# A change to a kernel

A Trainium2 kernel in Tile for eight cores. Each change is traced through the code before it is run; then its result is given, and at the end why.

## The inputs

From the reference program:

~~~python
kernel_name = 'mk_conv_seq_d2_conv_nchw192_r2_9e36c9'
~~~

The reference program's inputs, by name, type and shape, before any split over the cores:

~~~text
x: bfloat16 [8, 96, 64, 64]
L0_conv_plk_filter: bfloat16 [96, 1, 17, 17]
L0_conv_bn1_gamma: bfloat16 [96]
L0_conv_bn1_beta: bfloat16 [96]
L0_conv_bn1_mean: bfloat16 [96]
L0_conv_bn1_var: bfloat16 [96]
L0_conv_pw_weight: bfloat16 [96, 96]
L0_conv_bn2_gamma: bfloat16 [96]
L0_conv_bn2_beta: bfloat16 [96]
L0_conv_bn2_mean: bfloat16 [96]
L0_conv_bn2_var: bfloat16 [96]
L0_conv_se_w1: bfloat16 [32, 96]
L0_conv_se_b1: bfloat16 [32]
L0_conv_se_w2: bfloat16 [96, 32]
L0_conv_se_b2: bfloat16 [96]
L0_conv_gamma: bfloat16 [1]
L1_conv_ln_g: bfloat16 [96]
L1_conv_ln_b: bfloat16 [96]
L1_conv_W_in: bfloat16 [96, 384]
L1_conv_conv_w: bfloat16 [192, 4]
L1_conv_conv_b: bfloat16 [192]
L1_conv_W_xproj: bfloat16 [192, 38]
L1_conv_W_dt: bfloat16 [6, 192]
L1_conv_b_dt: bfloat16 [192]
L1_conv_A_log: bfloat16 [192, 16]
L1_conv_D: bfloat16 [192]
L1_conv_W_out: bfloat16 [192, 96]
~~~

## The kernel

This version passes the check below. Lines that stand in the diff are not repeated here, as marked.

~~~python
import numpy as np
import concourse.bass as bass
import concourse.tile as tile
from concourse import mybir
from concourse.kernels.custom_comms.mesh import (
    tile_mesh_allgather_device,
    tile_mesh_alltoall_device,
)
F32 = mybir.dt.float32
BF = mybir.dt.bfloat16
AF = mybir.ActivationFunctionType
ALU = mybir.AluOpType
GROUPS = [list(range(8))]
ALL = ("core_a", "core_b", "hbm")
def input_shard_spec():
    return {
        "L0_conv_plk_filter": (ALL, None, None, None),
        "L0_conv_bn1_gamma": (ALL,),
        "L0_conv_bn1_beta": (ALL,),
        "L0_conv_bn1_mean": (ALL,),
        "L0_conv_bn1_var": (ALL,),
    }
def rev(ap):
    a = [list(d) for d in ap.ap]
    st, n = a[-1]
    return bass.AP(ap.tensor, ap.offset + st * (n - 1), a[:-1] + [[-st, n]])
def raw(t, off, dims):
    a = t[:]
    return bass.AP(a.tensor, a.offset + off, dims)
def kernel(tc: tile.TileContext, ins: dict, outs: list) -> None:
    nc = tc.nc
    out = outs[0]
    pid = nc.partition_id()
    eye = np.eye(128, dtype=np.float32)
    flip = eye[::-1]
    cmat = np.zeros((128, 96), np.float32)
    cmat[0:96] = 96.0 * eye[0:96, 0:96] - 1.0
    consts = nc.inline_tensor(np.concatenate([eye, flip, np.tile(eye[:, 0:12], (1, 8)), cmat], 1), name="k_consts")
    x = ins["x"]
    g = lambda k: ins[k]
    KB = 1024
    with (
        tc.sbuf_pool(name="persist", bufs=1) as pp,
        tc.sbuf_pool(name="ov", bufs=1) as ov,
        tc.psum_pool(name="pg", bufs=1) as pg,
        tc.tile_pool(name="dram", bufs=1, space=bass.MemoryType.DRAM) as dp,
    ):
        O_D = (0, 16384)
        O_CR = 32768
        O_DA = 57344
        O_HH = O_DA + 5 * 4096
        O_HC = O_HH + 6144
        O_YB = O_HC + 6144
        O_MINE = O_YB + 4096
        O_TT = O_MINE + 2048
        O_DT = O_TT + 12288
        O_DTX = O_DT + 12288
# ... lines 58 to 63 stand in the diff
        bn1p = pp.tile([12, 4], BF, name="bn1p")
        for j, k in enumerate(("gamma", "beta", "mean", "var")):
            nc.gpsimd.dma_start(bn1p[:, j : j + 1], raw(g("L0_conv_bn1_" + k), 0, [[1, 12], [1, 1]]))
        cst = pp.tile([128, 448], F32, name="cst")
        nc.gpsimd.dma_start(cst[:], consts[:, :])
        cb = pp.tile([128, 352], BF, name="cb")
        ident = cb[:, 0:128]
        flipb = cb[:, 128:256]
        eps = pp.tile([96, 1], F32, name="eps")
        nc.vector.memset(eps[:], 1e-5)
        u = [pp.tile([128, 4096], BF, name=f"u{t}") for t in range(3)]
        z = [pp.tile([128, 4096], BF, name=f"z{t}") for t in range(2)]
        A = [pp.tile([128, 16], F32, name=f"A{t}") for t in range(2)]
        st = [pp.tile([128, 16], F32, name=f"st{t}") for t in range(3)]
        diagD = [pp.tile([128, 128], BF, name=f"diagD{t}") for t in range(2)]
        Wo = [pp.tile([128, 96], BF, name=f"Wo{t}") for t in range(3)]
        Fd = dp.tile([12 * 1152 + 128], BF, name="Fd")
        Cd = [dp.tile([16, 4096], BF, name=f"Cd{d}") for d in range(2)]
        Dd = [dp.tile([8 * 128 * 1024], BF, name=f"Dd{d}") for d in range(2)]
        def colload(dst, src, n, eng=None):
            (eng or nc.gpsimd).dma_start(dst, raw(src, 0, [[1, n], [1, 1]]))
        def bn_fold(p, name, n):
            s = pp.tile([n, 2], F32, name=name)
            r = pp.tile([n, 1], F32, name=name + "r")
            nc.scalar.activation(r[:], p[:, 3:4], AF.Ln, bias=eps[0:n, 0:1])
            nc.scalar.activation(r[:], r[:], AF.Exp, scale=-0.5)
            nc.vector.tensor_tensor(s[:, 0:1], p[:, 0:1], r[:], ALU.mult)
            nc.vector.tensor_tensor(r[:], p[:, 2:3], s[:, 0:1], ALU.mult)
            nc.vector.tensor_tensor(s[:, 1:2], p[:, 1:2], r[:], ALU.subtract)
            return s
        def nat(ap, jj):
            k, h = jj // 2, jj % 2
            return ap[:, k * 1024 : k * 1024 + 1024].rearrange("p (j h l) -> p h j l", h=2, l=64)[:, h]
        tri = (0, 1, 0)
        flip_flop = [0]
        def evac(o, i):
            flip_flop[0] ^= 1
            if flip_flop[0]:
                return nc.vector.tensor_copy(o, i)
            return nc.scalar.copy(o, i)
        def bank():
            return pg.tile([128, 512], F32, name="bank", bufs=8, offset=0)
        T = ov.tile([128, 108, 2, 64], BF, name="T", offset=0)
        xc = ov.tile([96, 4096], BF, name="xc", offset=27648)
        xbn = ov.tile([96, 4096], BF, name="xbn", offset=35840)
        xin = ov.tile([128, 12, 40, 8], BF, name="xin", offset=44032)
        Fs = ov.tile([12, 18, 64], BF, name="Fs", offset=51712)
        fl = ov.tile([12, 17, 17], BF, name="fl", offset=54016)
        zpad = ov.tile([12, 128], BF, name="zpad", offset=54656)
        ftail = ov.tile([12, 8], BF, name="ftail", offset=54912)
        send = ov.tile([128, 8, 12, 32], BF, name="send", offset=O_DA)
        recv = ov.tile([128, 8, 12, 32], BF, name="recv", offset=O_TT)
# ... lines 116 to 122 stand in the diff
        nc.vector.memset(Fs[:], 0.0)
        nc.sync.dma_start(raw(Fd, 12 * 1152, [[128, 1], [1, 128]]), zpad[0:1, :])
        with tc.high_priority():
            nc.vector.tensor_copy(Fs[:, 1:18, 55:64], fl[:, :, 0:9])
            nc.vector.tensor_copy(Fs[:].rearrange("c a b -> c (a b)")[:, 128:1152].rearrange("c (a b) -> c a b", b=64)[:, :, 0:8], fl[:, 0:16, 9:17])
            nc.vector.tensor_copy(ftail[:], fl[:, 16, 9:17])
            nc.sync.dma_start(raw(Fd, 0, [[1152, 12], [1, 1152]]), Fs[:].rearrange("c a b -> c (a b)"))
            nc.sync.dma_start(raw(Fd, 1152, [[1152, 12], [1, 8]]), ftail[:])
        for q in range(4):
            for b in range(2):
                lastT = nc.sync.dma_start(
                    T[b * 64 : b * 64 + 64, q * 27 : q * 27 + 27, :, :].rearrange("p m a w -> p (m a w)"),
                    raw(Fd, b * 64 + q * 27 * 128, [[1, 64], [1, 27 * 128]]),
                )
            for b in range(2):
                for e in range(2):
                    p0 = b * 64 + e * 32
                    nc.vector.memset(T[p0 : p0 + 32, q * 27 : q * 27 + 27, :, e * 56 : e * 56 + 8], 0.0)
        nc.vector.tensor_copy(cb[:, 0:256], cst[:, 0:256])
        nc.vector.tensor_copy(cb[:, 256:352], cst[:, 352:448])
        bn1f = bn_fold(bn1p, "bn1f", 12)
        ps = bank()
        nc.tensor.matmul(ps[0:96, 0:2], cst[0:12, 256:352], bn1f[:], start=True, stop=True)
        bn1s = pp.tile([96, 2], F32, name="bn1s")
        nc.vector.tensor_copy(bn1s[:], ps[0:96, 0:2])
        nc.vector.memset(xin[:, :, 0:4, :], 0.0)
        nc.vector.memset(xin[:, :, 36:40, :], 0.0)
        for h in range(4):
            sl = slice(h * 1024, h * 1024 + 1024)
            nc.vector.tensor_scalar(xbn[:, sl], xc[:, sl], bn1s[:, 0:1], bn1s[:, 1:2], ALU.mult, ALU.add)
        for i4 in range(8):
            ps = bank()
            for ii in range(4):
                i = i4 * 4 + ii
                nc.tensor.matmul(
                    ps[:, ii * 96 : ii * 96 + 96], xbn[:, i * 128 : i * 128 + 128], cb[0:96, 0:96], start=True, stop=True
                )
            evac(
                xin[:, :, 4 + i4 * 4 : 8 + i4 * 4, :].rearrange("p c i n -> p i c n"),
                ps[:, 0:384].rearrange("p (i n c) -> p i c n", c=12, n=8),
            )
        bn2p = pp.tile([96, 4], BF, name="bn2p")
        for j, k in enumerate(("gamma", "beta", "mean", "var")):
            colload(bn2p[:, j : j + 1], g("L0_conv_bn2_" + k), 96)
        bn2s = bn_fold(bn2p, "bn2s", 96)
        for c in range(12):
            ps = bank()
            for m in range(9):
                nc.tensor.matmul(
                    ps[:, 0:256],
                    T[:, c * 9 + m, :, :].rearrange("p a w -> p (a w)"),
                    xin[:, c, m : m + 32, :].rearrange("p i n -> p (i n)"),
                    start=(m == 0),
                    stop=(m == 8),
                )
            evac(
                send[:, :, c, :].rearrange("p n i -> p i n"),
                ps[:, 0:256].rearrange("p (i n) -> p i n", n=8),
            )
            if c in (5, 11):
                cs0, cs1 = {5: (0, 6), 11: (6, 12)}[c]
                tile_mesh_alltoall_device(
                    tc,
                    recv[:, :, cs0:cs1, :].rearrange("p r c i -> p r (c i)"),
                    send[:, :, cs0:cs1, :].rearrange("p r c i -> p r (c i)"),
# ... lines 188 to 198 stand in the diff
        nc.gpsimd.dma_start(misc[:, 2:3], raw(g("L0_conv_gamma"), 0, [[0, 96], [1, 1]]))
# ... lines 200 to 208 stand in the diff
            colload(vec[0][:, j : j + 1], g(k), 128)
            for r in range(2):
                nc.gpsimd.dma_start(vec[1][r * 64 : r * 64 + 64, j : j + 1], raw(g(k), 128, [[1, 64], [1, 1]]))
        al = [pp.tile([128, 16], BF, name=f"al{t}") for t in range(2)]
        nc.gpsimd.dma_start(al[0][:], raw(g("L1_conv_A_log"), 0, [[16, 128], [1, 16]]))
        Wxl = [pp.tile([128, 38], BF, name=f"Wxl{t}") for t in range(2)]
        nc.gpsimd.dma_start(Wxl[0][:], raw(g("L1_conv_W_xproj"), 0, [[38, 128], [1, 38]]))
        nc.gpsimd.dma_start(Wo[0][:], raw(g("L1_conv_W_out"), 0, [[96, 128], [1, 96]]))
        for r in range(2):
            sl = slice(r * 64, r * 64 + 64)
            nc.gpsimd.dma_start(al[1][sl, :], raw(g("L1_conv_A_log"), 128 * 16, [[16, 64], [1, 16]]))
# ... lines 220 to 233 stand in the diff
        pwl = pp.tile([96, 96], BF, name="pwl")
        nc.gpsimd.dma_start(pwl[:], g("L0_conv_pw_weight")[:, :])
        w1l = pp.tile([32, 96], BF, name="w1l")
        nc.gpsimd.dma_start(w1l[:], g("L0_conv_se_w1")[:, :])
# ... lines 238 to 274 stand in the diff
        ps = bank()
        nc.tensor.matmul(ps[0:96, 0:96], pwl[:], cb[0:96, 0:96], start=True, stop=True)
        nc.tensor.matmul(ps[0:96, 128:160], w1l[:], cb[0:32, 0:32], start=True, stop=True)
        nc.tensor.matmul(ps[0:32, 256:352], w2l[:], cb[0:96, 0:96], start=True, stop=True)
        nc.vector.tensor_copy(pwT[:], ps[0:96, 0:96])
# ... lines 280 to 299 stand in the diff
                hg[:, i4 * 512 : i4 * 512 + 512],
                ps[0:96, :],
                AF.Gelu,
                bias=bn2s[:, 1:2],
# ... lines 304 to 309 stand in the diff
        nc.vector.tensor_scalar_mul(pmb[:], pm[:], 1.0 / 4096)
        ps = bank()
        nc.tensor.matmul(ps[0:32, 0:1], w1T[:], pmb[:], start=True, stop=True)
        a1 = pp.tile([32, 1], BF, name="a1")
        nc.scalar.activation(a1[:], ps[0:32, 0:1], AF.Relu, bias=miscf[0:32, 0:1])
        ps = bank()
        nc.tensor.matmul(ps[0:96, 0:1], w2T[:], a1[:], start=True, stop=True)
        ag = pp.tile([96, 1], F32, name="ag")
        nc.scalar.activation(ag[:], ps[0:96, 0:1], AF.Tanh, bias=miscf[:, 1:2], scale=0.5)
        nc.vector.tensor_scalar(ag[:], ag[:], 1.0, miscf[:, 2:3], ALU.add, ALU.mult)
# ... lines 320 to 357 stand in the diff
                for k in range(4):
                    nc.tensor.matmul(
                        ps[po : po + dn, :],
                        Wc[:, k, d0 : d0 + dn],
                        src[:, 1 + k + j * 512 : 1 + k + j * 512 + 512],
                        start=(k == 0),
                        stop=(k == 3),
                    )
        def z_mm(ps, zi, j):
            if zi == 0:
                nc.tensor.matmul(ps[:], Win[:, 192:320], xnf[:, 4 + j * 512 : 516 + j * 512], start=True, stop=True)
            else:
                for src, po in ((xnf, 0), (xnb, 64)):
                    nc.tensor.matmul(
                        ps[po : po + 64, :], Win[:, 320:384], src[:, 4 + j * 512 : 516 + j * 512], start=True, stop=True
                    )
        def blk(ap):
            return ap.rearrange("p (j l) -> p j l", l=64)
        def cnat(ap, h):
            return ap.rearrange("p (j h l) -> p h j l", h=2, l=64)[:, h]
        class Chunk:
            pass
        def chunk_tiles(k):
# ... lines 381 to 387 stand in the diff
        def xproj_mm(ps, k, h):
            for t in range(3):
                nc.tensor.matmul(ps[:], Wx2[:, t, :], nat(u[t], 2 * k + h), start=(t == 0), stop=(t == 2))
        def bt_mm(ps, k):
            for j in range(8):
                for t in range(3):
                    nc.tensor.matmul(
                        ps[:, j * 32 : j * 32 + 32],
                        u[t][:, (k * 8 + j) * 128 : (k * 8 + j) * 128 + 128],
                        WxB[:, t, :],
                        start=(t == 0),
                        stop=(t == 2),
                    )
        def diag_write(c, d):
            for h in range(2):
                nc.sync.dma_start(
                    raw(Dd[d], h * 64 * 1024, [[1040, 64], [128 * 1024, 8], [1, 16]]), c.BT[h * 64 : h * 64 + 64, :, d, :]
                )
        def c_write(c, k):
            for d in range(2):
                nc.sync.dma_start(Cd[d][:, k * 1024 : k * 1024 + 1024], c.dtr[64 * d + 6 : 64 * d + 22, :])
        def dt_mm(ps, c, t, h):
            nc.tensor.matmul(ps[:], WdF[:, t, :], c.dtr[:, h * 512 : h * 512 + 512], start=True, stop=True)
        def dtx_mul(c, k, t, h):
# ... lines 412 to 424 stand in the diff
            nc.sync.dma_start(
                Dt[:].rearrange("p j l s -> p j (l s)"), raw(Dd[d], 0, [[1024, 128], [128 * 1024, 8], [1, 1024]])
            )
            Dcur[d, k] = Dt
# ... lines 429 to 489 stand in the diff
                    mm(ps)
                    old = list(pend)
                    pend.clear()
                    pend.append(lambda: ev(ps))
# ... lines 494 to 513 stand in the diff
            def silu():
                flush()
                for t in range(3):
                    sl = u[t][:, k * 1024 : k * 1024 + 1024]
                    nc.scalar.activation(sl, sl, AF.Silu)
                for zi, kk in zl:
                    sl = z[zi][:, kk * 1024 : kk * 1024 + 1024]
                    nc.scalar.activation(sl, sl, AF.Silu)
                nc.scalar.preload_act_table_set("natural_log_exp_and_others")
            slots.append(silu)
            pair(lambda ps: bt_mm(ps, k), lambda ps: nc.scalar.copy(c.BT[:].rearrange("p a d s -> p (a d s)"), ps[:, 0:256]))
            for h in range(2):
                pair(lambda ps, h=h: xproj_mm(ps, k, h), lambda ps, h=h: nc.scalar.copy(c.dtr[:, h * 512 : h * 512 + 512], ps[:]))
            def wr():
                flush()
                diag_write(c, 0)
# ... lines 530 to 550 stand in the diff
            b0 = 4096 - n0 - 512
            ps = pg.tile([96, 512], F32, name="bgb", bufs=2, offset=12288)
            nc.tensor.matmul(ps[:], Wo[0][:], u[0][:, n0 : n0 + 512], start=True, stop=False)
            nc.tensor.matmul(ps[:], Wo[1][:], u[1][:, n0 : n0 + 512], start=False, stop=False)
            nc.tensor.matmul(ps[:], Wo[2][:], rev(u[1][:, b0 : b0 + 512]), start=False, stop=False)
            nc.tensor.matmul(ps[:], Wo[0][:], rev(u[2][:, b0 : b0 + 512]), start=False, stop=True)
            mine = ov.tile([96, 512], BF, name="mine", bufs=2, offset=O_MINE)
            nc.scalar.copy(mine[:], ps[:])
            every = ov.tile([96, 8, 512], BF, name="every", bufs=2, offset=O_XN)
            tile_mesh_allgather_device(tc, every[:], mine[:], "R p f -> S p R f", replica_groups=GROUPS)
            nc.sync.dma_start(out[:, :, :, :].rearrange("b c h w -> c b (h w)")[:, :, n0 : n0 + 512], every[:])
        units = []
        for k in range(4):
            for t in range(3):
                for h0, nh in ((0, 1), (1, 1)) if (k == 3 and t == 2) else ((0, 2),):
                    for s in range(16):
                        units.append((k, t, s, h0, nh))
        NU = len(units)
        dAs, bs, hs_, Crs, yp = {}, {}, {}, {}, {}
        def emit_exp(n):
            k, t, s, h0, nh = units[n]
            dA = ov.tile([128, 1024], F32, name="dA", bufs=5, offset=O_DA)
            nc.scalar.activation(
                dA[:, 0 : nh * 512], C[k].dt[t][:, h0 * 512 : (h0 + nh) * 512], AF.Exp, scale=A[tri[t]][:, s : s + 1]
            )
            dAs[n] = dA
# ... lines 577 to 582 stand in the diff
                for j in range(8):
# ... lines 584 to 590 stand in the diff
                            ds = slice(d * 64, d * 64 + 64)
                            nc.tensor.matmul(
                                bps[ds, i, ocol], C[k].dtxT[hs, j, 1, ds], Dcur[d, k][hs, j, :, s], start=True, stop=True
                            )
            bs[n] = bps
            if k < 3 and s == 15:
                if t == 1:
                    d_load(k + 1, 0)
                if t == 2:
                    d_load(k + 1, 1)
        def emit_cload(n):
            k, t, s, h0, nh = units[n]
            if s % 4:
                return
            w = nh * 512
            c0 = k * 1024 + h0 * 512
            Cr = ov.tile([128, 4, 1024], BF, name="Cr", bufs=3, offset=O_CR)
            for d, lo, n_ in (((t // 2, 0, 128),) if t != 1 else ((0, 0, 64), (1, 64, 64))):
                nc.sync.dma_start(Cr[lo : lo + n_, :, 0:w], raw(Cd[d], s * 4096 + c0, [[0, n_], [4096, 4], [1, w]]))
            for i in range(4):
                Crs[n + i] = Cr
        def emit_scan(n):
            k, t, s, h0, nh = units[n]
            w = nh * 512
            hh = ov.tile([128, 1024], BF, name="hh", bufs=3, offset=O_HH)
            nc.vector.tensor_tensor_scan(
                hh[:, 0:w],
                dAs.pop(n)[:, 0:w],
                bs.pop(n)[:].rearrange("p a b -> p (a b)")[:, 0:w],
                0.0 if k == 0 else st[t][:, s : s + 1],
                ALU.mult,
                ALU.add,
            )
            hs_[n] = hh
        def emit_state(n):
            k, t, s, h0, nh = units[n]
            if k < 3 or (nh == 1 and h0 == 0):
                nc.scalar.copy(st[t][:, s : s + 1], hs_[n][:, nh * 512 - 1 : nh * 512])
        def emit_c(n):
            k, t, s, h0, nh = units[n]
            w = nh * 512
            if s == 0 and h0 == 0:
                yp[k, t] = pg.tile([128, 2, 512], F32, name="yps", offset=8192)
            hC = ov.tile([128, 1024], BF, name="hC", bufs=3, offset=O_HC)
            nc.gpsimd.tensor_tensor(hC[:, 0:w], hs_[n][:, 0:w], Crs[n][:, s % 4, 0:w], ALU.mult)
            for i in range(nh):
                nc.tensor.matmul(
                    yp[k, t][:, h0 + i, :], ident, hC[:, i * 512 : i * 512 + 512], start=(s == 0 and h0 == 0), stop=(s == 15 and h0 == 1)
                )
        def finish(n):
            k, t, s, h0, nh = units[n]
            if s != 15:
                return
            yps = yp[k, t]
            c0 = k * 1024 + h0 * 512
            w = nh * 512
            if h0 == 0:
                for h in range(2):
                    nc.tensor.matmul(yps[:, h, :], diagD[tri[t]][:], nat(u[t], 2 * k + h), start=(h >= nh), stop=(h < nh))
            zz = z[tri[t]][:, c0 : c0 + w] if t < 2 else rev(z[0][:, 4096 - c0 - w : 4096 - c0])
            yb = ov.tile([128, 1024], BF, name="yb", bufs=2, offset=O_YB)
            nc.scalar.copy(yb[:, 0:w], yps[:].rearrange("p a b -> p (a b)")[:, h0 * 512 : h0 * 512 + w])
# ... lines 653 to 659 stand in the diff
        bg = []
        cnt = 0
        for n in range(NU):
            k, t, s, h0, nh = units[n]
            if t == 0 and s == 0:
                bg = background(k + 1) if k < 3 else []
                cnt = 0
            emit_cload(n)
            if n + LE < NU:
                emit_exp(n + LE)
            if n + 1 < NU:
                emit_b(n + 1)
            emit_scan(n)
            if n >= 1:
                emit_state(n - 1)
# ... lines 675 to 682 stand in the diff
~~~

## The check

Each version is built for the chip and then run in the instruction-level simulator with its race detector on. The run must end, and the outputs must be finite and agree with the reference within bounds. A version can fail by a data race, a semaphore race, a deadlock, NaN or inf, wrong values, a read of memory that it has not written, or a refusal by the build. The simulator fills memory that was never written with NaN and refuses most reads of bytes that still belong to an earlier tile. Tile gives a tile its slot at its first write; tiles of one tag take their slots in the order in which the code first writes them, while other ready work may be reordered; a deadlock over slots is found when the kernel is built.

## Change 1, to the kernel above

~~~diff
--- before.py
+++ after.py
@@ -58,6 +58,7 @@
         O_DTR = O_DTX + 6144
         O_BT = O_DTR + 4096
         O_XN = O_BT + 1024
+        O_X = O_XN + 16448
         msched = tc.manual_schedule(engines={mybir.EngineType.Activation})
         msched.__enter__()
         nc.scalar.preload_act_table_set("natural_log_exp_and_others")
@@ -116,7 +117,7 @@
         zt = ov.tile([128, 1024], BF, name="zt", offset=O_DTR)
         nc.sync.dma_start(fl[:], g("L0_conv_plk_filter")[:, :, :, :].rearrange("c o h w -> c (o h) w"))
         for n in range(8):
-            (nc.scalar, nc.sync)[n % 2].dma_start(
+            nc.scalar.dma_start(
                 xc[n * 12 : n * 12 + 12, :], x[n, bass.ds(pid * 12, 12), :, :].rearrange("c h w -> c (h w)")
             )
         nc.vector.memset(zpad[:], 0.0)
@@ -188,11 +189,11 @@
                     replica_groups=GROUPS,
                 )
         ones = pp.tile([96, 96], BF, name="ones")
-        nc.gpsimd.memset(ones[:], 1.0)
+        nc.vector.memset(ones[:], 1.0)
         eps96 = pp.tile([96, 1], F32, name="eps96")
-        nc.gpsimd.memset(eps96[:], 96.0 * 96.0 * 1e-5)
-        nc.gpsimd.memset(Wo[1][:], 0.0)
-        nc.gpsimd.memset(Wo[2][:], 0.0)
+        nc.vector.memset(eps96[:], 96.0 * 96.0 * 1e-5)
+        nc.vector.memset(Wo[1][:], 0.0)
+        nc.vector.memset(Wo[2][:], 0.0)
         misc = pp.tile([96, 5], BF, name="misc")
         colload(misc[0:32, 0:1], g("L0_conv_se_b1"), 32)
         colload(misc[:, 1:2], g("L0_conv_se_b2"), 96)
@@ -200,9 +201,9 @@
         colload(misc[:, 3:4], g("L1_conv_ln_g"), 96)
         colload(misc[:, 4:5], g("L1_conv_ln_b"), 96)
         miscf = pp.tile([96, 5], F32, name="miscf")
-        nc.gpsimd.tensor_copy(miscf[0:32, 0:1], misc[0:32, 0:1])
-        nc.gpsimd.tensor_copy(miscf[:, 1:5], misc[:, 1:5])
-        nc.gpsimd.tensor_scalar_mul(miscf[:, 1:3], miscf[:, 1:3], 0.5)
+        nc.vector.tensor_copy(miscf[0:32, 0:1], misc[0:32, 0:1])
+        nc.vector.tensor_copy(miscf[:, 1:5], misc[:, 1:5])
+        nc.vector.tensor_scalar_mul(miscf[:, 1:3], miscf[:, 1:3], 0.5)
         vec = [pp.tile([128, 3], BF, name=f"vec{t}") for t in range(2)]
         vecf = [pp.tile([128, 3], F32, name=f"vecf{t}") for t in range(2)]
         for j, k in enumerate(("L1_conv_conv_b", "L1_conv_b_dt", "L1_conv_D")):
@@ -220,14 +221,14 @@
             nc.gpsimd.dma_start(Wxl[1][sl, :], raw(g("L1_conv_W_xproj"), 128 * 38, [[38, 64], [1, 38]]))
             nc.gpsimd.dma_start(Wo[1 + r][sl, :], raw(g("L1_conv_W_out"), 128 * 96, [[96, 64], [1, 96]]))
         WdF = pp.tile([128, 3, 128], BF, name="WdF")
-        nc.gpsimd.memset(WdF[:], 0.0)
+        nc.vector.memset(WdF[:], 0.0)
         wd = g("L1_conv_W_dt")
         nc.gpsimd.dma_start(WdF[0:6, 0, :], wd[:, 0:128])
         nc.gpsimd.dma_start(WdF[64:70, 2, :], wd[:, 0:128])
         nc.gpsimd.dma_start(WdF[0:6, 1, 0:64], wd[:, 128:192])
         nc.gpsimd.dma_start(WdF[64:70, 1, 64:128], wd[:, 128:192])
         Win = pp.tile([128, 384], BF, name="Win")
-        nc.gpsimd.memset(Win[96:128, :], 0.0)
+        nc.vector.memset(Win[96:128, :], 0.0)
         nc.gpsimd.dma_start(Win[0:96, :], g("L1_conv_W_in")[:, :])
         cw = pp.tile([96, 768], BF, name="cw")
         nc.gpsimd.dma_start(cw[:], raw(g("L1_conv_conv_w"), 0, [[0, 96], [1, 768]]))
@@ -238,37 +239,39 @@
         w2l = pp.tile([96, 32], BF, name="w2l")
         nc.gpsimd.dma_start(w2l[:], g("L0_conv_se_w2")[:, :])
         Wc = pp.tile([128, 4, 192], BF, name="Wc")
-        nc.gpsimd.memset(Wc[96:128, :, :], 0.0)
+        nc.vector.memset(Wc[96:128, :, :], 0.0)
         cwv = cw[:].rearrange("p (d k) -> p k d", k=4)
         for k in range(4):
-            nc.gpsimd.tensor_tensor(Wc[0:96, k, :], Win[0:96, 0:192], cwv[:, k, :], ALU.mult)
+            nc.vector.tensor_tensor(Wc[0:96, k, :], Win[0:96, 0:192], cwv[:, k, :], ALU.mult)
         Wx2 = pp.tile([128, 3, 128], BF, name="Wx2")
         WxB = pp.tile([128, 3, 32], BF, name="WxB")
-        nc.gpsimd.memset(Wx2[:], 0.0)
-        nc.gpsimd.memset(WxB[:], 0.0)
+        nc.vector.memset(Wx2[:], 0.0)
+        nc.vector.memset(WxB[:], 0.0)
         for rows, t, wl, c, cB in (
             (slice(0, 128), 0, 0, 0, 0),
             (slice(0, 128), 2, 0, 64, 16),
             (slice(0, 64), 1, 1, 0, 0),
             (slice(64, 128), 1, 1, 64, 16),
         ):
-            nc.gpsimd.tensor_copy(Wx2[rows, t, c : c + 6], Wxl[wl][rows, 0:6])
-            nc.gpsimd.tensor_copy(Wx2[rows, t, c + 6 : c + 22], Wxl[wl][rows, 22:38])
-            nc.gpsimd.tensor_copy(WxB[rows, t, cB : cB + 16], Wxl[wl][rows, 6:22])
+            nc.vector.tensor_copy(Wx2[rows, t, c : c + 6], Wxl[wl][rows, 0:6])
+            nc.vector.tensor_copy(Wx2[rows, t, c + 6 : c + 22], Wxl[wl][rows, 22:38])
+            nc.vector.tensor_copy(WxB[rows, t, cB : cB + 16], Wxl[wl][rows, 6:22])
         for t in range(2):
-            nc.gpsimd.tensor_copy(vecf[t][:], vec[t][:])
-            nc.gpsimd.tensor_scalar_mul(diagD[t][:], ident, vecf[t][:, 2:3])
+            nc.vector.tensor_copy(vecf[t][:], vec[t][:])
+            nc.vector.tensor_scalar_mul(diagD[t][:], ident, vecf[t][:, 2:3])
+        msk = pp.tile([128, 64], BF, name="msk")
+        nc.vector.tensor_tensor(msk[:], ident[:, 0:64], ident[:, 64:128], ALU.add)
         xnf = ov.tile([128, 4100], BF, name="xnf", offset=O_XN)
         xnb = ov.tile([128, 4100], BF, name="xnb", offset=O_XN + 8224)
         for xn in (xnf, xnb):
-            nc.gpsimd.memset(xn[96:128, :], 0.0)
-            nc.gpsimd.memset(xn[0:96, 0:4], 0.0)
-        xr = ov.tile([96, 4096], BF, name="xr", offset=O_DA + 8192)
+            nc.vector.memset(xn[96:128, :], 0.0)
+            nc.vector.memset(xn[0:96, 0:4], 0.0)
+        xr = ov.tile([96, 4096], BF, name="xr", offset=O_X)
         with tc.issue_after(lastT.ins):
             nc.sync.dma_start(xr[:], x[bass.ds(pid, 1), :, :, :].rearrange("a c h w -> (a c) (h w)"))
         nc.scalar.preload_act_table(AF.Gelu)
         h1 = ov.tile([96, 4096], BF, name="h1", offset=0)
-        hg = ov.tile([96, 4096], BF, name="hg", offset=O_DA)
+        hg = ov.tile([96, 4096], BF, name="hg", offset=O_D[1])
         pwT = pp.tile([96, 96], BF, name="pwT")
         w1T = pp.tile([96, 32], BF, name="w1T")
         w2T = pp.tile([32, 96], BF, name="w2T")
@@ -280,20 +283,16 @@
         nc.vector.tensor_copy(w1T[:], ps[0:96, 128:160])
         nc.vector.tensor_copy(w2T[:], ps[0:32, 256:352])
         acc = pp.tile([96, 8], F32, name="acc")
-        for i4 in range(8):
+        msched.__exit__(None, None, None)
+        msched = tc.manual_schedule(engines={mybir.EngineType.Activation, mybir.EngineType.PE})
+        msched.__enter__()
+        def h1_part(i4):
             ps = bank()
             for ii in range(4):
                 i = i4 * 4 + ii
                 nc.tensor.matmul(ps[0:96, ii * 128 : ii * 128 + 128], recv[:, :, :, i].rearrange("p r c -> p (r c)"), flipb, start=True, stop=True)
-            first = nc.vector.tensor_copy(h1[:, i4 * 512 : i4 * 512 + 512], ps[0:96, :])
-            if i4 == 1:
-                with tc.issue_after(first.ins):
-                    nc.vector.memset(zt[:], 0.0)
-                for d in range(2):
-                    for e in range(2):
-                        nc.sync.dma_start(
-                            raw(Dd[d], e * 524288, [[4096, 128], [1024, 4], [1, 1024]]), raw(zt, 0, [[1024, 128], [0, 4], [1, 1024]])
-                        )
+            return nc.vector.tensor_copy(h1[:, i4 * 512 : i4 * 512 + 512], ps[0:96, :])
+        def pw_part(i4):
             ps = bank()
             nc.tensor.matmul(ps[0:96, :], pwT[:], h1[:, i4 * 512 : i4 * 512 + 512], start=True, stop=True)
             nc.scalar.activation(
@@ -304,6 +303,29 @@
                 scale=bn2s[:, 0:1],
                 accum_out=acc[:, i4 : i4 + 1],
             )
+        LAG = 2
+        for i4 in range(8 + LAG):
+            if i4 < 8:
+                first = h1_part(i4)
+            if i4 >= LAG:
+                pw_part(i4 - LAG)
+            if i4 == 1:
+                with tc.issue_after(first.ins):
+                    nc.vector.memset(zt[:], 0.0)
+                for d in range(2):
+                    for e in range(2):
+                        nc.sync.dma_start(
+                            raw(Dd[d], e * 524288, [[4096, 128], [1024, 4], [1, 1024]]), raw(zt, 0, [[1024, 128], [0, 4], [1, 1024]])
+                        )
+        cen = {}
+        def ln_pre(hf):
+            ps = bank()
+            nc.tensor.matmul(
+                ps[0:96, :], cb[0:96, 256:352], xr[:, hf * 512 : hf * 512 + 512], start=True, stop=False
+            )
+            cen[hf] = ps
+        for hf in (0, 7, 1, 6):
+            ln_pre(hf)
         pm = pp.tile([96, 1], F32, name="pm")
         nc.vector.reduce_sum(pm[:], acc[:], axis=mybir.AxisListType.X)
         pmb = pp.tile([96, 1], BF, name="pmb")
@@ -320,38 +342,31 @@
         nc.scalar.preload_act_table_set("natural_log_exp_and_others")
         cs = pp.tile([96, 96], BF, name="cs")
         nc.vector.tensor_scalar_mul(cs[:], cb[0:96, 256:352], ag[:, 0:1])
-        xm = {}
-        def ln_stats(q):
-            xm[q] = ov.tile([96, 1024], BF, name="xm", bufs=4, offset=O_DA + 16384)
-            lnv = ov.tile([96, 1024], F32, name="lnv", offset=O_DA + 24576)
-            sqs = []
-            for hf in range(2):
-                sl = slice(q * 1024 + hf * 512, q * 1024 + hf * 512 + 512)
-                ps = bank()
-                nc.tensor.matmul(ps[0:96, :], cb[0:96, 256:352], xr[:, sl], start=True, stop=False)
-                nc.tensor.matmul(ps[0:96, :], cs[:], hg[:, sl], start=False, stop=True)
-                nc.vector.tensor_copy(xm[q][:, hf * 512 : hf * 512 + 512], ps[0:96, :])
-                sq = ov.tile([96, 512], BF, name="sq", bufs=2, offset=O_DA + 32768)
-                nc.scalar.activation(sq[:], ps[0:96, :], AF.Square, scale=1.0 / 96)
-                ps2 = bank()
-                nc.tensor.matmul(ps2[0:96, :], ones[:], sq[:], start=True, stop=True)
-                sqs.append(ps2)
-            return lnv, sqs
-        def ln_apply(q, stats):
-            lnv, sqs = stats
-            rstd = ov.tile([96, 1024], BF, name="rstd", bufs=2, offset=O_DA + 28672)
-            for hf in range(2):
-                hs = slice(hf * 512, hf * 512 + 512)
-                nc.scalar.activation(lnv[:, hs], sqs[hf][0:96, :], AF.Ln, bias=eps96[:, 0:1], scale=96.0)
-                nc.scalar.activation(rstd[:, hs], lnv[:, hs], AF.Exp, scale=-0.5)
-                nc.vector.tensor_tensor(xm[q][:, hs], xm[q][:, hs], rstd[:, hs], ALU.mult)
-        def ln_f(q):
+        xm, sqd, lnv = {}, {}, {}
+        def ln_center(hf):
+            xm[hf] = ov.tile([96, 512], BF, name="xm", bufs=8, offset=O_D[1] + 8192)
+            nc.tensor.matmul(cen[hf][0:96, :], cs[:], hg[:, hf * 512 : hf * 512 + 512], start=False, stop=True)
+            nc.vector.tensor_copy(xm[hf][:], cen[hf][0:96, :])
+            sqd[hf] = ov.tile([96, 512], BF, name="sq", bufs=2, offset=O_CR + 22528)
+            nc.vector.tensor_tensor(sqd[hf][:], xm[hf][:], xm[hf][:], ALU.mult)
+        def ln_var(hf):
+            ps = bank()
+            nc.tensor.matmul(ps[0:96, :], ones[:], sqd[hf][:], start=True, stop=True)
+            return ps
+        def ln_ln(hf, src):
+            lnv[hf] = ov.tile([96, 512], F32, name="lnv", bufs=2, offset=O_CR + 16384)
+            nc.scalar.activation(lnv[hf][:], src, AF.Ln, bias=eps96[:, 0:1], scale=1.0 / 96)
+        def ln_apply(hf):
+            rstd = ov.tile([96, 512], BF, name="rstd", bufs=2, offset=O_CR + 20480)
+            nc.scalar.activation(rstd[:], lnv[hf][:], AF.Exp, scale=-0.5)
+            nc.vector.tensor_tensor(xm[hf][:], xm[hf][:], rstd[:], ALU.mult)
+        def ln_f(hf):
             nc.vector.tensor_scalar(
-                xnf[0:96, 4 + q * 1024 : 4 + q * 1024 + 1024], xm[q][:], miscf[:, 3:4], miscf[:, 4:5], ALU.mult, ALU.add
-            )
-        def ln_b(q):
-            o = 4 + 4096 - (q + 1) * 1024
-            nc.vector.tensor_scalar(xnb[0:96, o : o + 1024], rev(xm[q][:]), miscf[:, 3:4], miscf[:, 4:5], ALU.mult, ALU.add)
+                xnf[0:96, 4 + hf * 512 : 4 + hf * 512 + 512], xm[hf][:], miscf[:, 3:4], miscf[:, 4:5], ALU.mult, ALU.add
+            )
+        def ln_b(hf):
+            o = 4 + 4096 - (hf + 1) * 512
+            nc.vector.tensor_scalar(xnb[0:96, o : o + 512], rev(xm[hf][:]), miscf[:, 3:4], miscf[:, 4:5], ALU.mult, ALU.add)
         def inproj_mm(ps, t, j):
             parts = (((xnf, 0, 128, 0),), ((xnf, 128, 64, 0), (xnb, 128, 64, 64)), ((xnb, 0, 128, 0),))[t]
             for src, d0, dn, po in parts:
@@ -381,7 +396,8 @@
             c = Chunk()
             c.dtr = ov.tile([128, 1024], BF, name="dtr", bufs=2, offset=O_DTR)
             c.dt = [ov.tile([128, 1024], BF, name=f"dt{t}", bufs=2, offset=O_DT + t * 4096) for t in range(3)]
-            c.dtx = [ov.tile([128, 1024], BF, name=f"dtx{t}", offset=O_DTX + t * 2048) for t in range(3)]
+            if k == 0:
+                c.dtx = [ov.tile([128, 1024], BF, name=f"dtx{t}", offset=O_DTX + t * 2048) for t in range(3)]
             c.dtxT = ov.tile([128, 8, 3, 128], BF, name="dtxT", bufs=2, offset=O_TT)
             c.BT = ov.tile([128, 8, 2, 16], BF, name="BT", bufs=2, offset=O_BT)
             return c
@@ -412,13 +428,14 @@
             nc.vector.tensor_tensor(
                 cnat(c.dtx[t][:], h), blk(c.dt[t][:, h * 512 : h * 512 + 512]), nat(u[t], 2 * k + h), ALU.mult
             )
-        def tr_mm(ps, c, j):
-            for t in range(3):
-                nc.tensor.matmul(
-                    ps[:, t * 128 : t * 128 + 128], c.dtx[t][:, j * 128 : j * 128 + 128], ident, start=True, stop=True
-                )
-        def tr_out(c, j):
-            return c.dtxT[:, j, :, :].rearrange("p t d -> p (t d)")
+        def tr_mm(ps, c, t, e):
+            for j in range(4):
+                o = (e * 4 + j) * 128
+                nc.tensor.matmul(ps[:, j * 128 : j * 128 + 128], c.dtx[t][:, o : o + 128], ident, start=True, stop=True)
+        def tr_out(c, t, e):
+            return c.dtxT[:, e * 4 : e * 4 + 4, t, :]
+        def tr_in(ps):
+            return ps[:].rearrange("p (j d) -> p j d", d=128)
         Dcur = {}
         def d_load(k, d):
             Dt = ov.tile([128, 8, 64, 16], BF, name=f"D{d}", offset=O_D[d])
@@ -429,61 +446,76 @@
         for t in range(2):
             nc.scalar.activation(A[t][:], al[t][:], AF.Exp)
             nc.gpsimd.tensor_scalar_mul(A[t][:], A[t][:], -1.0)
-        s0 = ln_stats(0)
-        s3 = ln_stats(3)
-        ln_apply(0, s0)
-        ln_apply(3, s3)
-        ln_f(0)
-        ln_b(3)
         C = {0: chunk_tiles(0)}
         c = C[0]
-        for t in range(3):
-            for h in range(2):
+        four = (0, 7, 1, 6)
+        var = {}
+        for i, hf in enumerate(four):
+            ln_center(hf)
+            if i >= 1:
+                var[four[i - 1]] = ln_var(four[i - 1])
+        var[6] = ln_var(6)
+        for hf in four:
+            ln_ln(hf, var[hf][0:96, :])
+            ln_apply(hf)
+            (ln_f if hf < 2 else ln_b)(hf)
+        for h in range(2):
+            for t in (0, 2, 1):
                 ps = bank()
                 inproj_mm(ps, t, h)
                 nc.scalar.activation(nat(u[t], h), blk(ps[:]), AF.Silu, bias=vecf[tri[t]][:, 0:1])
-        ln_f(3)
-        ln_b(0)
-        ps = bank()
-        bt_mm(ps, 0)
-        nc.vector.tensor_copy(c.BT[:].rearrange("p a d s -> p (a d s)"), ps[:, 0:256])
+        nc.scalar.preload_act_table(AF.Softplus)
+        ps_bt = bank()
+        bt_mm(ps_bt, 0)
+        ps_x = [bank(), bank()]
+        for h in range(2):
+            xproj_mm(ps_x[h], 0, h)
+        nc.vector.tensor_copy(c.BT[:].rearrange("p a d s -> p (a d s)"), ps_bt[:, 0:256])
         diag_write(c, 0)
         diag_write(c, 1)
         for h in range(2):
-            ps = bank()
-            xproj_mm(ps, 0, h)
-            nc.vector.tensor_copy(c.dtr[:, h * 512 : h * 512 + 512], ps[:])
+            (nc.vector.tensor_copy, nc.scalar.copy)[h](c.dtr[:, h * 512 : h * 512 + 512], ps_x[h][:])
         c_write(c, 0)
         d_load(0, 0)
-        for zi, j in ((0, 0), (0, 1), (1, 0), (1, 1), (0, 6), (0, 7)):
-            ps = bank()
-            z_mm(ps, zi, j)
-            nc.scalar.activation(z[zi][:, j * 512 : j * 512 + 512], ps[:], AF.Silu)
-        for t in range(3):
+        Dq = ov.tile([128, 8, 64, 4], BF, name="Dq", offset=O_YB)
+        for eng, j0, j1 in ((nc.vector, 0, 5), (nc.gpsimd, 5, 8)):
+            n = j1 - j0
+            eng.tensor_tensor(
+                Dq[:, j0:j1],
+                c.BT[:, j0:j1, 0, 0:4].unsqueeze(2).to_broadcast([128, n, 64, 4]),
+                msk[:].unsqueeze(1).unsqueeze(3).to_broadcast([128, n, 64, 4]),
+                ALU.mult,
+            )
+        def soft_mm(t):
             for h in range(2):
                 ps = bank()
                 dt_mm(ps, c, t, h)
                 nc.scalar.activation(c.dt[t][:, h * 512 : h * 512 + 512], ps[:], AF.Softplus, bias=vecf[tri[t]][:, 1:2])
                 dtx_mul(c, 0, t, h)
+        def tr_part(t, engs):
+            for e in range(2):
+                ps = bank()
+                tr_mm(ps, c, t, e)
+                engs[e](tr_out(c, t, e), tr_in(ps))
+        for t in range(3):
+            soft_mm(t)
         nc.scalar.preload_act_table_set("natural_log_exp_and_others")
-        s1 = ln_stats(1)
-        s2 = ln_stats(2)
-        for j in range(8):
-            ps = bank()
-            tr_mm(ps, c, j)
-            nc.vector.tensor_copy(tr_out(c, j), ps[:, 0:384])
-        ln_apply(1, s1)
-        ln_apply(2, s2)
-        for q in (1, 2):
-            ln_f(q)
-            ln_b(q)
-        d_load(0, 1)
+        tr_part(0, (nc.vector.tensor_copy, nc.vector.tensor_copy))
+        later = (2, 3, 4, 5)
+        msched.__exit__(None, None, None)
+        msched = tc.manual_schedule(engines={mybir.EngineType.Activation})
+        msched.__enter__()
         def bg_bank():
             return pg.tile([128, 512], F32, name="bgb", bufs=2, offset=12288)
+        ZL = {1: ((0, 0), (1, 0), (0, 3)), 2: ((0, 1), (0, 2), (1, 1)), 3: ((1, 2), (1, 3))}
         def background(k):
             c = C[k] = chunk_tiles(k)
             slots = []
             pend = []
+            def flush():
+                for o in pend:
+                    o()
+                pend.clear()
             def pair(mm, ev):
                 def f():
                     ps = bg_bank()
@@ -494,20 +526,51 @@
                     for o in old:
                         o()
                 slots.append(f)
-            def flush():
-                for o in pend:
-                    o()
-                pend.clear()
             def upre(t, h):
                 def ev(ps):
                     nc.scalar.activation(nat(u[t], 2 * k + h), blk(ps[:]), AF.Identity, bias=vecf[tri[t]][:, 0:1])
                 pair(lambda ps: inproj_mm(ps, t, 2 * k + h), ev)
             def zpre(zi, j):
                 pair(lambda ps: z_mm(ps, zi, j), lambda ps: nc.scalar.copy(z[zi][:, j * 512 : j * 512 + 512], ps[:]))
+            if k == 1:
+                for t in (1, 2):
+                    for e in range(2):
+                        pair(
+                            lambda ps, t=t, e=e: tr_mm(ps, C[0], t, e),
+                            lambda ps, t=t, e=e: nc.scalar.copy(tr_out(C[0], t, e), tr_in(ps)),
+                        )
+                for hf in (2, 5, 3, 4):
+                    def cmm(ps, hf=hf):
+                        sl = slice(hf * 512, hf * 512 + 512)
+                        nc.tensor.matmul(ps[0:96, :], cb[0:96, 256:352], xr[:, sl], start=True, stop=False)
+                        nc.tensor.matmul(ps[0:96, :], cs[:], hg[:, sl], start=False, stop=True)
+                    def cev(ps, hf=hf):
+                        xm[hf] = ov.tile([96, 512], BF, name="xm", bufs=8, offset=O_D[1] + 8192)
+                        sqd[hf] = ov.tile([96, 512], BF, name="sq", bufs=2, offset=O_CR + 22528)
+                        nc.scalar.copy(xm[hf][:], ps[0:96, :])
+                        nc.scalar.activation(sqd[hf][:], ps[0:96, :], AF.Square)
+                    def vmm(ps, hf=hf):
+                        nc.tensor.matmul(ps[0:96, :], ones[:], sqd[hf][:], start=True, stop=True)
+                    def vev(ps, hf=hf):
+                        ln_ln(hf, ps[0:96, :])
+                        ln_apply(hf)
+                        ln_f(hf)
+                        ln_b(hf)
+                    pair(cmm, cev)
+                    slots.append(flush)
+                    pair(vmm, vev)
+                slots.append(flush)
+                def rest():
+                    for hf in (0, 1):
+                        ln_b(hf)
+                    for hf in (6, 7):
+                        ln_f(hf)
+                    d_load(0, 1)
+                slots.append(rest)
             for t in range(3):
                 for h in range(2):
                     upre(t, h)
-            zl = [(1, k)] + ([(0, k)] if k < 3 else [])
+            zl = ZL[k]
             for zi, kk in zl:
                 for h in range(2):
                     zpre(zi, 2 * kk + h)
@@ -530,21 +593,29 @@
                 diag_write(c, 1)
                 c_write(c, k)
             slots.append(wr)
+            pre = [
+                ov.tile([128, 1024], F32, name=f"pre{t}", offset=(O_X, O_X + 4096, O_DTX + 2048)[t]) for t in range(3)
+            ]
+            for t in range(3):
+                for h in range(2):
+                    pair(
+                        lambda ps, t=t, h=h: dt_mm(ps, c, t, h),
+                        lambda ps, t=t, h=h: nc.scalar.copy(pre[t][:, h * 512 : h * 512 + 512], ps[:]),
+                    )
             def soft():
+                flush()
                 for t in range(3):
-                    for h in range(2):
-                        ps = bg_bank()
-                        dt_mm(ps, c, t, h)
-                        nc.scalar.activation(
-                            c.dt[t][:, h * 512 : h * 512 + 512], ps[:], AF.Softplus, bias=vecf[tri[t]][:, 1:2]
-                        )
-                        dtx_mul(c, k, t, h)
+                    nc.scalar.activation(c.dt[t][:], pre[t][:], AF.Softplus, bias=vecf[tri[t]][:, 1:2])
                 nc.scalar.preload_act_table_set("natural_log_exp_and_others")
-            slots.append(lambda: None)
-            slots.append(lambda: None)
+                c.dtx = [ov.tile([128, 1024], BF, name=f"dtx{t}", offset=O_DTX + t * 2048) for t in range(3)]
             slots.append(soft)
-            for j in range(8):
-                pair(lambda ps, j=j: tr_mm(ps, c, j), lambda ps, j=j: nc.scalar.copy(tr_out(c, j), ps[:, 0:384]))
+            for t in range(3):
+                slots.append(lambda t=t: [dtx_mul(c, k, t, h) for h in range(2)])
+            for t in range(3):
+                for e in range(2):
+                    pair(
+                        lambda ps, t=t, e=e: tr_mm(ps, c, t, e), lambda ps, t=t, e=e: nc.scalar.copy(tr_out(c, t, e), tr_in(ps))
+                    )
             slots.append(flush)
             return slots
         def out_piece(n0):
@@ -577,6 +648,7 @@
         def emit_b(n):
             k, t, s, h0, nh = units[n]
             bps = pg.tile([128, 2, 512], F32, name="bps", bufs=2, offset=0)
+            dsrc = Dq if n < 4 else Dcur.get((t // 2, k))
             for i in range(nh):
                 h = h0 + i
                 hs = slice(h * 64, h * 64 + 64)
@@ -584,7 +656,7 @@
                     ocol = slice(j * 64, j * 64 + 64)
                     if t != 1:
                         nc.tensor.matmul(
-                            bps[:, i, ocol], C[k].dtxT[hs, j, t, :], Dcur[t // 2, k][hs, j, :, s], start=True, stop=True
+                            bps[:, i, ocol], C[k].dtxT[hs, j, t, :], dsrc[hs, j, :, s], start=True, stop=True
                         )
                     else:
                         for d in range(2):
@@ -653,7 +725,7 @@
             nc.vector.tensor_tensor(u[t][:, c0 : c0 + w], yb[:, 0:w], zz, ALU.mult)
             for q in {(2, 1): (4, 5), (2, 2): (2, 3), (3, 1): (6, 7), (3, 2): (1 - h0,)}.get((k, t), ()):
                 out_piece(q * 512)
-        LE = 3
+        LE = 4
         for n in range(LE):
             emit_exp(n)
         emit_b(0)
@@ -675,8 +747,9 @@
                 emit_c(n - 1)
                 finish(n - 1)
             cnt += 1
-            if bg and cnt > 2:
-                bg.pop(0)()
+            for _ in range(2 if n < 10 else 1):
+                if bg and (cnt > 2 or k == 0):
+                    bg.pop(0)()
         emit_c(NU - 1)
         finish(NU - 1)
         msched.__exit__(None, None, None)
~~~

### Trace

1. Hunks in order.
- O_X = O_XN + 16448; all eight `xc` loads on the Activation queue.
- Setup memsets, copies and scalings move from gpsimd to vector.
- New `msk`; `xr` moves to O_X, `hg` to O_D[1].
- PE joins the manual schedule for the prologue; h1/pw are split with LAG 2; `ln_pre` opens four `cen` banks.
- LayerNorm is in 512-wide halves: `xm` (8 bufs) at O_D[1]+8192, `sq` at O_CR+22528, `lnv` at O_CR+16384, `rstd` at O_CR+20480.
- Foreground z is removed; `Dq` at O_YB replaces D0 for units 0 to 3; transposes go per (t, e).
- `background(1)` takes over the transposes for t=1,2, halves 2,5,3,4, `d_load(0, 1)` and z by `ZL`.
- `pre` tiles at O_X, O_X+4096, O_DTX+2048; later-chunk `dtx` is made in `soft`.
- LE becomes 4; two pops per unit while n < 10, starting at once for k=0.

2. Space. O_DA=57344, O_HH=77824, O_YB=90112, O_TT=96256, O_DT=108544, O_DTX=120832, O_DTR=126976, O_BT=131072, O_XN=132096, so O_X=148544 and `xr` ends at 156736. Persist, each tile rounded to 32 bytes: through `Wo` 44928; bn tiles 192; `ones` through `WxB` 6688; `msk`, `pwT`, `w1T`, `w2T`, `acc`, `pm`, `pmb`, `a1`, `ag`, `cs` 928. That is 52736, and the total is 209472. The Trainium skill's SBUF page gives about 208 KiB usable, so about 3,400 bytes remain.

3. `Dq` values. `msk[p, l]` is 1 where p mod 64 = l, so `Dq[p,j,l,s]` = BT[p,j,0,s] on that diagonal. `diag_write` steps 1040 = 1024 + 16 per row, the same diagonal. Bytes 90112..94208 are those of `yb`, first written in `finish(15)`; the last `Dq` read is emit_b(3). Layout and lifetime agree.

4. Variance scale. Before: 96·Σ(x/96)² = Σx²/96. Now: Σx² with `scale=1.0 / 96`. Equal.

5. Are the prologue banks enough with four `cen` groups open? Numbering from n: cen n..n+3, SE n+4 and n+5, var n+6..n+9. Even if the var(1) bank n+8 reuses cen(0), that was read by `ln_center(0)` two centres earlier; if n+9 reuses cen(7), that is likewise done. Inproj from n+10 can reuse the cen banks, which the four centres have read. PE program order meets no later producer.

6. `pre` and `dA`. pre0 and pre1 cover `xr`, whose last reader is cmm(4), ahead in the slot list. pre2 covers dtx1 and dtx2, read by `tr_mm` earlier; the new `c.dtx` comes after `soft` reads `pre`. With LE 4, `exp(n+4)` needs dA(n-1), released by scan(n-1), and five buffers suffice.

7. D1 in time? The slot list for k=1: transposes 1-4; three slots per half, 5-16; flush 17; `rest` 18. Pops are 1,2 at n=0; 3,4 at n=1; 5,6 at n=2; and so on to 15,16 at n=7 and 17,18 at n=8. `emit_b(16)` runs at n=15, after `Dcur[1, 0]` is set.

8. Does the LayerNorm scratch share bytes with live tiles? `Cr` is 8192 bytes × 3 at 32768: slots 32768, 40960, 49152..57344. `lnv` is 49152..53248, `rstd` 53248..55296, `sq` 55296..57344. All three lie in the third `Cr` buffer. `emit_cload` makes Cr tiles at n=0, 4, 8; the third serves units 8 to 11 and is last read by `hC(11)`.

9. When is the scratch last written? vmm(4) is slot 16 at n=7, but its `vev` stays in `pend` until flush slot 17, at the end of n=8. `emit_cload(8)` stands at the head of n=8. In code order, `ln_ln(4)` therefore needs bytes held by the third Cr until `hC(11)`.

10. Can `hC(11)` run first? It needs scan(11), which writes `hh` number 11. `hh` has 3 buffers, so number 11 needs number 8 released, and `emit_state(8)` reads number 8: `nc.scalar.copy(st[t][:, s : s + 1], ...)`. That copy is issued at n=9 on Activation, under `tc.manual_schedule(engines={mybir.EngineType.Activation})`, behind `ln_ln(4)` of n=8. The cycle is ln_ln(4) → Cr release → hC(11) → scan(11) → hh slot → state(8) → ln_ln(4).

11. Could reordering break it? The Cr loads run on SP, which is not manually ordered, and depend only on `c_write(c, 0)`. By then the four foreground halves have released `sq`, `lnv` and `rstd`, because inproj consumes their results. All three Cr loads can then take slots at once. `sq` for half 2, written in the flush at n=2, would wait for `hC(11)`, while exp(7) stands behind it on Activation and scan(7) needs exp(7). That is a tighter cycle. A placement that keeps Cr out of the third buffer until `rstd(4)` is free escapes; no printed line enforces it.

12. Is z ready for `finish`? The foreground z loop is gone. upre is slots 19-24, zpre 25-30, silu 31. Pops before `finish(15)` at n=16: 20 + 6 = 26. Slot 26 evacuates only z[0][:,0:512]; the evacuation of 512:1024 runs with slot 27, after `finish(15)`, and silu at n=20. `zz = z[tri[t]][:, c0 : c0 + w]` then reads 0:1024, half of it never written and none through Silu. This fault is independent of the scheduler, but is met only if the build completes.

13. Weighing. Two faults stand. The unwritten z half is certain in the simulator. The slot cycle over 49152..57344 is met earlier, at build time, both in code order and when the Cr loads run ahead; only a favourable placement avoids it. The forecast is a deadlock found by the build, with the read of unwritten z as the alternative if the scheduler escapes.

Verdict before the run: it deadlocks (chance of passing: 4 in 100).

### Result

The version read memory that it had not written, or went out of bounds.

~~~text
concourse.bass_interp.WorkerFailure: Worker process crashed during simulation: 1 (exit code 1), 2 (exit code 1), 3 (exit code 1), 4 (exit code 1), 5 (exit code 1), 6 (exit code 1), 7 (exit code 1), 8 (exit code 1)
Worker 1 raised RuntimeError: Attempt to read data for sbuf tensor z0_128 (id: 13) accessed memory that's partially uninitialized
(The other workers' errors are in this exception's `raised`, and on stderr.)
~~~

## Trying a fix

Step 12 found this fault. `z0_128` is `z[0]`, read through `zz` in `finish(15)` at n=16; "partially uninitialized" is its unwritten half 512:1024. A repair must pop slot 31, `silu`, by n=15. Raising the pop count does so without another table switch; the later chunks' `silu` slots precede their reads.

~~~diff
--- before.py
+++ after.py
@@ -748,5 +748,5 @@
                 finish(n - 1)
             cnt += 1
-            for _ in range(2 if n < 10 else 1):
+            for _ in range(2 if n < 16 else 1):
                 if bg and (cnt > 2 or k == 0):
                     bg.pop(0)()
~~~

Two pops per unit for n below 16 make 32 by the end of n=15, so slot 31 runs `silu` before `finish(15)`. The first 20 slots keep their places, so the slot cycle of steps 9 to 11, which the build escaped, should stay escaped. The 52 slots end sooner and no tile or byte is added. A changed schedule could still meet that cycle, and a later fault may have been hidden behind the unwritten read. Chance of passing: 77 in 100.

The patched version passed the check.

The run confirms that slot 31 at n=15 comes before `finish(15)` and that the build still finds no deadlock; the patched version was not run on a chip. The patch cures the fault and keeps z in the background, giving up the slower pop rate for n=10 to 15. "A repair must pop slot 31" is too strong: a fill of z[0] columns 0:1024, with Silu, ahead of the units would also do, if `(0, 0)` is then dropped from `ZL[1]` so that the background does not write those columns again.

## Why change 1 failed

A read waits only for writers that precede it in code order. The writer of the second half came after the read, so no dependency could make the read wait. Before the change the foreground loop over `(0, 0), (0, 1)` wrote both halves with `AF.Silu` before any unit. By the code's own order a chip would be harmed too: it would multiply by stale bytes and by z without Silu (not run).

The trace in hindsight. Step 12 found the cause with the right count, yet step 13 ranked steps 8 to 11 above it.

Step 8 said that "the third serves units 8 to 11", assuming fixed rotation of the three `Cr` buffers. A slot is taken from the free ones at the first write. In code order `emit_cload(8)` comes after `hC(3)`, the last reader of the first `Cr`. That load can take 32768..40960 and leave 49152..57344 to `sq`, `lnv` and `rstd`. Step 10's chain holds only if the load takes the third buffer, so the claims of steps 9 and 13 that code order meets the cycle do not follow.

Step 11 offered an early grab of all three buffers as a second route; it does not hold. Tile keeps the first writes of overlapping placed tiles in program order. `emit_cload(8)` stands after the writes of `sq` for halves 2, 5, 3 and 4 in the code, so its load cannot take the third buffer before those tiles are written and last used. The run reached the simulator, so the build found no such deadlock. Which buffer each load took is not shown. The patched version keeps the same overlap and built as well.

A certain fault ranks above a possible one, and step 13 itself called step 12's certain.

Step 5 miscounts slightly: the centres of halves 7, 1 and 6 all stand between `ln_center(0)` and the `var(1)` matmul. Its conclusion is not affected.

To carry over. When foreground work moves into a background slot list, count the slots popped before the first reader, including the one-slot delay of the evacuation. A slot cycle that needs one particular buffer of a multi-buffer tag is only possible until that choice is shown, and ranks below a certain unwritten read.
